# A change to a kernel

A Trainium2 kernel in Tile for eight cores. Each change is traced through the code before it is run; then its result is given, and at the end why.

## The inputs

From the reference program:

~~~python
kernel_name = 'mk_seq_preln_d1_jaxref_r4_d149d0'
~~~

The reference program's inputs, by name, type and shape, before any split over the cores:

~~~text
L0_attn_x: bfloat16 [4, 2048, 256]
L0_attn_in_proj_w: bfloat16 [4, 1024, 256]
L0_attn_conv_w: bfloat16 [4, 512, 4]
L0_attn_conv_b: bfloat16 [4, 512]
L0_attn_x_proj_w: bfloat16 [4, 48, 512]
L0_attn_dt_proj_w: bfloat16 [4, 512, 16]
L0_attn_dt_proj_b: bfloat16 [4, 512]
L0_attn_A_log: bfloat16 [4, 512, 16]
L0_attn_D_skip: bfloat16 [4, 512]
L0_attn_out_proj_w: bfloat16 [4, 256, 512]
L0_attn_ln_w: bfloat16 [4, 256]
L0_attn_ln_b: bfloat16 [4, 256]
L0_ffn_w_gate: bfloat16 [704, 256]
L0_ffn_w_up: bfloat16 [704, 256]
L0_ffn_w_down: bfloat16 [256, 704]
~~~

## The kernel

This version passes the check below. Parts that the changes do not touch are left out, as marked.

~~~python
import numpy as np
import concourse.bass as bass
import concourse.tile as tile
from concourse import mybir
from concourse.libnrt import PhysicalAddress, get_dma_mask_from_physical
F = mybir.dt.float32
BF = mybir.dt.bfloat16
I32 = mybir.dt.int32
AF = mybir.ActivationFunctionType
OP = mybir.AluOpType
AX = mybir.AxisListType
P, T, NL, NC, NS = 128, 512, 4, 4, 16
EPS = 1e-5
PRE = "L0_attn_"
def input_shard_spec():
    return {
        "L0_attn_x": (("core_a", "core_b"), None, None),
        "L0_attn_conv_w": (None, "hbm", None),
        "L0_attn_conv_b": (None, "hbm"),
        "L0_attn_x_proj_w": (None, None, "hbm"),
        "L0_attn_dt_proj_w": (None, "hbm", None),
        "L0_attn_dt_proj_b": (None, "hbm"),
# ... lines 23 to 28 left out
class K:
    def __init__(self, tc, ins, out):
        self.tc, self.nc, self.ins, self.out = tc, tc.nc, ins, out
        self.now = self.pet = self.poolt = 0.0
        self.g = -NU
    def a(self, n):
        return self.ins[PRE + n]
    def pe_use(self, us, ready=0.0):
        self.pet = max(self.pet, self.now, ready) + us
        return self.pet + 0.3
    def room(self, lim=1.2):
        yield
        while self.pet > self.now + lim:
            yield
    def until(self, t):
        yield
        while self.now < t:
            yield
def pair_send(k, dst, src, sem):
    n = 16
    for arm in k.tc.SwitchCoreId([mybir.EngineType.Pool], n=128):
        me = arm.pa.phys
        pd = me ^ 1
        pa = PhysicalAddress.from_phys(pd)
        mask = get_dma_mask_from_physical(me, pd)
        assert bin(mask).count("1") == n
        k.cc.remote_dma(dst, src(arm.logical % 2) if callable(src) else src, remote_sem=sem, pid=pa.pnc, routing_id=pa.rid, dma_engine_mask=mask)
    return n
def rstd_small(k, mv, nt, res, sm):
    nc = k.nc
    v = sm.tile([P, nt], F, name="ln_v")
    nc.vector.tensor_scalar(v[:], mv[:, :, 1], EPS, None, OP.add)
    w = sm.tile([P, nt], F, name="ln_w_")
    nc.vector.tensor_scalar(w[:], mv[:, :, 1], -0.5, -0.5 * EPS, OP.mult, OP.add)
    yield
    hi = sm.tile([P, nt], I32, name="ln_i")
    nc.vector.tensor_scalar(hi[:], v[:].bitcast(I32), 1, None, OP.logical_shift_right)
    yield
    r = sm.tile([P, nt], F, name="ln_r")
    nc.vector.tensor_scalar(r[:].bitcast(I32), hi[:], -1.0, float(0x5F3759DF), OP.mult, OP.add)
    k.now += 0.35
    for _ in range(3):
        yield
        q = sm.tile([P, nt], F, name="ln_q")
# ... lines 73 to 76 left out
        r2 = sm.tile([P, nt], F, name="ln_r")
# ... lines 78 to 80 left out
    nm = sm.tile([P, nt], F, name="ln_nm")
    nc.vector.scalar_tensor_tensor(nm[:], mv[:, :, 0], -1.0, r[:], OP.mult, OP.mult)
    res += [r, nm]
def ln_tokens(k, srcs, dsts, sm=None, split=False):
    nc, sm = k.nc, sm or k.sm
    nt = len(srcs)
    mv = sm.tile([P, nt, 2], F, name="ln_mv")
    st = sm.tile([P, nt, 6], F, name="ln_st")
# ... lines 89 to 99 left out
    yield from k.until(t)
    for j, (x, d) in enumerate(zip(srcs, dsts)):
        if split and j % 2:
            nc.vector.tensor_scalar(d, x, r[:, j : j + 1], nm[:, j : j + 1], OP.mult, OP.add)
        else:
            nc.scalar.activation(d, x, AF.Identity, bias=nm[:, j : j + 1], scale=r[:, j : j + 1])
    yield from k.until(t + 0.4 * nt + 0.3)
MAGIC = 1.5 * 2**22
def pause(n):
    for _ in range(n):
        yield
def quant(k, x, out, nb, B, np_=P):
    nc = k.nc
    V = nc.vector
    W = B.W
    n = nb * 16
    us = lambda f: setattr(k, "now", k.now + f * n / 960.0 + 0.1)
    b3 = lambda ap: ap.rearrange("p (b e) -> p b e", e=16)
    am = B.sm.tile([P, 44], F, name="q_am")[:np_, :nb]
    V.tensor_reduce(am, b3(x), AX.X, OP.max, apply_absolute_value=True)
    us(1)
    yield
    sc = B.sm.tile([P, 44], F, name="q_sc")[:np_, :nb]
    V.tensor_scalar(sc, am, (1.0 + 4e-7) / 6.0, 1e-12, OP.mult, OP.max)
    yield
    iv = B.sm.tile([P, 44], F, name="q_iv")[:np_, :nb]
    V.reciprocal(iv, sc)
    yield
    us(0.4)
    yield
    t, m = (z[:np_, :n] for z in B.tmp())
    W.tensor_tensor(b3(t), b3(x), iv.unsqueeze(2).to_broadcast([np_, nb, 16]), OP.mult)
    us(1)
    yield
    V.tensor_scalar(m.bitcast(I32), t.bitcast(I32), 0x7F800000, None, OP.bitwise_and)
    yield
    V.tensor_scalar(m, m, 1.0, MAGIC, OP.max, OP.mult)
    us(1)
    yield
    V.tensor_tensor(t, t, m, OP.add)
    us(1)
    yield
    V.tensor_tensor(t, t, m, OP.subtract)
    us(1)
    yield
    if len(out.shape) == 3:
        j = out.shape[1]
        sj = sc.rearrange("p (j b) -> p j b", j=j).unsqueeze(3).to_broadcast([np_, j, nb // j, 16])
        W.tensor_tensor(
            out.rearrange("p j (b e) -> p j b e", e=16), t.rearrange("p (j b e) -> p j b e", j=j, e=16), sj, OP.mult
        )
    else:
        W.tensor_tensor(b3(out), b3(t), sc.unsqueeze(2).to_broadcast([np_, nb, 16]), OP.mult)
    us(1)
    yield
def load_small(k):
    nc = k.nc
    casts = []
    def ld(name, shape, src, eng, swap=False):
        t = k.cp.tile(shape, BF, name=name + "_b")
        if swap:
            eng.dma_start(out=t[:, :, 0], in_=src[:, :, 0])
            eng.dma_start(out=t[0:64, :, 1], in_=src[64:128, :, 1])
            eng.dma_start(out=t[64:128, :, 1], in_=src[0:64, :, 1])
        else:
            eng.dma_start(out=t[:], in_=src)
        f = k.cp.tile(shape, F, name=name)
        casts.append(lambda: nc.gpsimd.tensor_copy(f[:], t[:]))
        return f
    with nc.allow_non_contiguous_dma(reason="small parameter loads"):
        k.convw = ld("convw", [P, NL, 2, 4], k.a("conv_w").rearrange("l (b p) k -> p l b k", p=P), nc.scalar)
        k.cbr = k.cp.tile([P, 256], BF, name="cbr")
        for lo, hi, so in ((0, 128, 0), (128, 192, 192), (192, 256, 128)):
            nc.scalar.dma_start(out=k.cbr[0:97:32, lo:hi], in_=k.a("conv_b")[:, so : so + hi - lo])
        k.ones = k.cp.tile([P, T], BF, name="ones")
        nc.vector.memset(k.ones[:], 1.0)
        k.dtb = ld("dtb", [P, NL, 2], k.a("dt_proj_b").rearrange("l (b p) -> p l b", p=P), nc.gpsimd, True)
        k.alog = ld("alog", [P, NL, 2, NS], k.a("A_log").rearrange("l (b p) n -> p l b n", p=P), nc.scalar, True)
        k.dsk = ld("dsk", [P, NL, 2], k.a("D_skip").rearrange("l (b p) -> p l b", p=P), nc.gpsimd, True)
        k.lnw = ld("lnw", [P, NL, 2], k.a("ln_w").rearrange("l (b p) -> p l b", p=P), nc.gpsimd)
        k.lnb = ld("lnb", [P, NL, 2], k.a("ln_b").rearrange("l (b p) -> p l b", p=P), nc.gpsimd)
        for n in ("lnw", "lnb"):
            t = k.cp.tile([P, 256], BF, name=n + "3")
            nc.gpsimd.dma_start(out=t[:], in_=k.a(n[:2] + "_" + n[2:])[NL - 1, :].unsqueeze(0).to_broadcast([P, 256]))
            setattr(k, n + "3", t)
    return casts
def make_A(k):
    nc = k.nc
    V = nc.vector
    n = NL * 2 * NS
    fl = lambda t: t[:].rearrange("p l b n -> p (l b n)")
    v = fl(k.alog)
    LOG2E = 1.4426950408889634
    L_HI = 0.693145751953125
    L_LO = 1.42860682030941723212e-6
    M0 = 1.5 * 2**23
    kf2 = k.fs.tile([P, 704], F, name="q_t")
# ... lines 197 to 200 left out
    r2 = k.fs.tile([P, 704], F, name="q_m")
# ... lines 202 to 214 left out
    k.A = k.cp.tile([P, NL, 2, NS], F, name="A_neg")
    V.tensor_tensor(fl(k.A), p, ki.bitcast(F), OP.mult)
def weight_loads(k, l):
    nc = k.nc
    st = k.wst
    inw, ow = k.a("in_proj_w"), k.a("out_proj_w")
    half = k.half
    wi_n = k.lp.tile([P, 4, 256], BF, name="wi_n")
    for g in range(2):
        nc.sync.dma_start(
            out=wi_n[:, 2 * g : 2 * g + 2, :],
            in_=inw[l, bass.ds(half * 256 + g * 512, 256), :].rearrange("(b p) m -> p b m", p=P),
        )
    wo_n = k.lp.tile([P, 2, 512], BF, name="wo_n")
    nc.sync.dma_start(out=wo_n[:, :, 0:256], in_=ow[l, :, bass.ds(half * 256, 256)].rearrange("(b p) i -> p b i", p=P))
    nc.sync.dma_start(out=wo_n[:, :, 256:512], in_=ow[l, :, bass.ds(256 - half * 256, 256)].rearrange("(b p) i -> p b i", p=P))
    xp_n = st.tile([48, 256], BF, name="xp_n")
    for lo, hi, so in ((0, 128, 0), (128, 192, 192), (192, 256, 128)):
        nc.sync.dma_start(out=xp_n[:, lo:hi], in_=k.a("x_proj_w")[l][:, so : so + hi - lo])
    dw_n = st.tile([P, 2, 16], BF, name="dw_n")
    dws = k.a("dt_proj_w")[l].rearrange("(b p) r -> p b r", p=P)
    nc.sync.dma_start(out=dw_n[:, 0], in_=dws[:, 0])
    nc.sync.dma_start(out=dw_n[0:64, 1], in_=dws[64:128, 1])
    nc.sync.dma_start(out=dw_n[64:128, 1], in_=dws[0:64, 1])
    k.stage[l] = (wi_n, wo_n, xp_n, dw_n)
def layer_weights(k, l):
    nc = k.nc
    w = k.W[l] = {}
    wp = k.wp
    wi_n, wo_n, xp_n, dw_n = k.stage.pop(l)
    w["wi"] = wp.tile([P, 2, 512], F, name="wi", bufs=1)
    for m in range(2):
        ps = k.pm.tile([P, 512], BF, name="mm")
        for b in range(4):
            nc.tensor.transpose(ps[:, b * P : (b + 1) * P], wi_n[:, b, m * P : (m + 1) * P], k.idb[:])
        yield
        nc.scalar.copy(w["wi"][:, m, :], ps[:])
    w["xp"] = wp.tile([P, 2, 48], F, name="xp", bufs=1)
    ps = k.pm.tile([P, 512], BF, name="mm")
# ... lines 254 to 259 left out
    for lo, hi, f in ((0, 16, 0.5), (16, 32, 0.25), (32, 48, 0.5)):
        nc.scalar.mul(w["xp"][:, :, lo:hi], pv[:, :, lo:hi], f)
    w["dw"] = wp.tile([16, 256], F, name="dw", bufs=1)
    nc.scalar.copy(w["dw"][:], ps[:16, 128:384])
    yield
    w["cw"] = wp.tile([P, 2, 4, P], F, name="cw", bufs=1)
    for b in range(2):
        for j in range(4):
            cw = w["cw"][:, b, j, :]
            if l == 0:
                nc.vector.tensor_scalar(cw, k.idf[:], k.convw[:, l, b, j : j + 1], None, OP.mult)
            else:
                nc.scalar.activation(cw, k.idf[:], AF.Copy, scale=k.convw[:, l, b, j : j + 1])
                if j % 2:
                    yield
    w["D"] = wp.tile([P, 2, P], F, name="dD")
# ... lines 276 to 279 left out
def out_weights(k, l):
    nc = k.nc
    w = k.W[l]
    wo_n = w["wo_n"]
    w["wo"] = k.wp.tile([P, 4, 256], F, name="wo", bufs=1)
    for g in range(2):
        ps = k.pm.tile([P, 512], BF, name="mm")
        for kk in range(2):
            kb = 2 * g + kk
            for ob in range(2):
                nc.tensor.transpose(
                    ps[:, kk * 256 + ob * P : kk * 256 + ob * P + P], wo_n[:, ob, kb * P : (kb + 1) * P], k.idb[:]
                )
        yield from k.until(k.pe_use(0.4))
        nc.scalar.mul(w["wo"][:, 2 * g : 2 * g + 2, :].rearrange("p a b -> p (a b)"), ps[:], 0.5)
    yield
def stage_ln0(k, c):
    nc = k.nc
    xb = k.lp.tile([P, 4, 256], BF, name="xbot")
    nc.sync.dma_start(out=xb[:], in_=k.a("x")[0, c * T : (c + 1) * T, :].rearrange("(j p) m -> p j m", p=P))
    if c:
        yield from k.until(k.now + 3.0)
    xh = k.hp.tile([P, 4, 256], F, name="xhat")
    yield from ln_tokens(k, [xb[:, j, :] for j in range(4)], [xh[:, j, :] for j in range(4)], split=c == 0)
    xT = k.xp.tile([P, 2, T], F, name="xT")
    k.xT[0, c] = xT
    for m in range(2):
        ps = k.pm.tile([P, T], F, name="mm")
        for j in range(4):
            nc.tensor.transpose(ps[:, j * P : (j + 1) * P], xh[:, j, m * P : (m + 1) * P], k.idf[:])
        yield from k.until(k.pe_use(0.6))
        if c == 0 and m == 0:
            nc.vector.tensor_copy(xT[:, m, :], ps[:])
        else:
            nc.scalar.copy(xT[:, m, :], ps[:])
    yield
def halves(ap):
    return ap.rearrange("p (h t) -> p h t", h=2)
def stage_A(k, l, c):
    nc = k.nc
    w, xT = k.W[l], k.xT[l, c]
    xs = k.xs
    if c == 0:
        nc.gpsimd.memset(xs[:, :, 0:3], 0.0)
    else:
        nc.gpsimd.tensor_copy(xs[:, :, 0:3], xs[:, :, T : T + 3])
    zs = k.ap.tile([P, 2, 2, 256], F, name="zs", bufs=3)
    xc = k.ap.tile([P, 2, T], F, name="xc")
    def proj(b):
        ps = k.pm.tile([P, T], F, name="mm")
        for m in range(2):
            nc.tensor.matmul(ps[:], w["wi"][:, m, b * P : (b + 1) * P], xT[:, m, :], start=m == 0, stop=m == 1)
        return ps
    def conv(out):
        ps = [k.pm.tile([P, T], F, name="mm") for _ in range(2)]
        for b in range(2):
            lr = slice(32 * l, 32 * l + 1)
            nc.tensor.matmul(
                ps[b][:], k.cbr[lr, b * P : (b + 1) * P], k.ones[lr, :], start=True, stop=False, tile_position=(32 * l, 0)
            )
        for j in range(4):
            if j:
                yield from k.room(1.0)
            k.pe_use(1.15)
            for b in range(2):
                for r in (0, 64):
                    cc = r if b == 0 else 64 - r
                    nc.tensor.matmul(
                        ps[b][cc : cc + 64],
                        w["cw"][r : r + 64, b, j, r : r + 64],
                        xs[r : r + 64, b, j : j + T],
                        start=False,
                        stop=j == 3,
                        tile_position=(r, cc),
                    )
        out += ps
    def tanh(dst, ps):
        nc.scalar.activation(dst, halves(ps[:]), AF.Tanh, scale=0.5)
    def gate(dst, ps):
        nc.vector.scalar_tensor_tensor(dst, dst, 1.0, halves(ps[:]), OP.add, OP.mult)
    def gate2(dst, ps):
        gate(dst, ps)
        k.now += 0.6
    p0 = proj(0)
    t0 = k.pe_use(2.1)
    yield from k.room()
    p1 = proj(1)
    t1 = k.pe_use(2.1)
    yield from k.until(t0)
    nc.scalar.copy(xs[:, 0, 3 : T + 3], p0[:])
    yield from k.until(t1)
    nc.scalar.copy(xs[:, 1, 3 : T + 3], p1[:])
    def z_first():
        yield from k.room()
        p2 = proj(2)
        t2 = k.pe_use(2.1)
        yield from k.until(t2)
        tanh(zs[:, :, 0, :], p2)
        yield from k.until(t2 + 1.0)
        gate2(zs[:, :, 0, :], p2)
    def z_second():
        yield from k.room()
        p3 = proj(3)
        t3 = k.pe_use(2.1)
        yield from k.until(t3)
        tanh(zs[:, :, 1, :], p3)
        yield from k.until(t3 + 0.9)
        gate2(zs[:, :, 1, :], p3)
    i = l * NC + c
    if i:
        yield from z_first()
    cv = []
    yield from conv(cv)
    p0, p1 = cv
    tc_ = k.pet + 0.3
    yield from k.until(tc_)
    tanh(halves(xc[:, 0, :]), p0)
    tanh(halves(xc[:, 1, :]), p1)
    t0 = k.now + 0.9
    yield from k.until(t0)
    gate2(halves(xc[:, 0, :]), p0)
    yield from k.until(t0 + 0.6)
    gate2(halves(xc[:, 1, :]), p1)
    yield from k.room()
    ps = k.pm.tile([P, T], F, name="mm")
    for b in range(2):
        nc.tensor.matmul(ps[:48], w["xp"][:, b, :], xc[:, b, :], start=b == 0, stop=b == 1)
    tx = k.pe_use(2.1)
    if i:
        yield from z_second()
    yield from k.until(tx)
    dp = k.ap.tile([48, T], F, name="dblp", bufs=1)
    nc.scalar.copy(dp[:], ps[:48])
    yield from k.until(max(k.now, tx) + 0.9)
    n = pair_send(k, k.dbl_r[i][:, :], dp[:], k.sems[2 * i])
    k.cc.wait_inc(k.sems[2 * i], n, acquire=[k.dbl_r[i][:, :]])
    k.act[i] = dict(zs=zs, xc=xc, dp=dp)
    if i == 0:
        k.z_late = (z_first, z_second)
def stage_B(k, l, c):
    nc = k.nc
    i = l * NC + c
    w, s = k.W[l], k.act[i]
    dr = k.ap.tile([P, T], F, name="dblr", bufs=1)[:48]
    nc.sync.dma_start(out=dr, in_=k.dbl_r[i][:, :])
    yield from k.until(k.now + 6.0)
    db = s["dp"]
    nc.vector.tensor_tensor(db[:], dr, db[:], OP.add)
    k.now += 0.6
    yield
    nc.sync.dma_start(out=k.bc_d[i][:, :], in_=db[16:48, :])
    de = k.ap.tile([P, 2, T], F, name="delta")
    du = k.ap.tile([P, 2, T], F, name="du")
    pss = []
    t = []
    for b in range(2):
        ps = k.pm.tile([P, T], F, name="mm")
        nc.tensor.matmul(ps[:], w["dw"][:, b * P : (b + 1) * P], db[:16, :], start=True, stop=True)
        t.append(k.pe_use(1.1))
        pss.append(ps)
    for b in range(2):
        yield from k.until(t[b])
        nc.scalar.activation(de[:, b, :], pss[b][:], AF.Softplus, bias=k.dtb[:, l, b : b + 1])
    s["bc"] = {}
    yield from k.until(k.now + 2.5)
    nc.vector.tensor_tensor(du[:], de[:], s["xc"][:], OP.mult)
    k.now += 1.1
    s.update(de=de, du=du)
    while i and k.g < (i - 1) * NU + 11:
        yield
    yield from k.room()
    ps = k.pm.tile([P, T], F, name="mm")
    for j in range(4):
        nc.tensor.transpose(ps[:, j * 48 : (j + 1) * 48], db[:, j * P : (j + 1) * P], k.idf[:48, :48])
    yield from k.until(k.pe_use(0.4))
    bT = s["bT"] = k.ap.tile([P, 4, 16], F, name="bT", bufs=1)
    nc.scalar.copy(bT[:], ps[:, :192].rearrange("p (j n) -> p j n", n=48)[:, :, 16:32])
    duT = s["duT"] = k.ap.tile([P, 4, 256], F, name="duT", bufs=1)
    for g in range(2):
        yield from k.room()
        ps = k.pm.tile([P, T], F, name="mm")
        for j in range(2):
            for b in range(2):
                tt = slice((2 * g + j) * P, (2 * g + j + 1) * P)
                nc.tensor.transpose(ps[:, j * 256 + b * P : j * 256 + b * P + P], du[:, b, tt], k.idf[:])
        yield from k.until(k.pe_use(0.5))
        nc.scalar.copy(duT[:, 2 * g : 2 * g + 2, :].rearrange("p j m -> p (j m)"), ps[:])
    yield
def bc_load(k, i, q):
    nc = k.nc
    if q >= 8:
        i, q = i + 1, q - 8
    if i >= NL * NC:
        return
    Bt = None
    Ct = k.bp.tile([P, 2, T], F, name="Ct")
    if q not in pe_pairs(i):
        Bt = k.bp.tile([P, 2, T], F, name="Bt", bufs=2)
        nc.sync.dma_start(out=Bt[:], in_=k.bc_d[i][2 * q : 2 * q + 2, :].unsqueeze(0).to_broadcast([P, 2, T]))
    nc.sync.dma_start(out=Ct[:], in_=k.bc_d[i][16 + 2 * q : 18 + 2 * q, :].unsqueeze(0).to_broadcast([P, 2, T]))
    k.act[i]["bc"][q] = (Bt, Ct)
NU = 16
POOL_B0 = (1, 3, 5, 9, 11, 14)
POOL_B = (1, 4, 8, 11, 14)
def pe_pairs(i):
    return (1, 3, 6) if i else (3, 6)
class Scan:
    def __init__(self, k):
        self.k = k
        self.dA, self.dB, self.hc, self.y, self.done, self.bd = {}, {}, {}, {}, {}, {}
        self.want, self.sub = 2 * pe_pairs(0)[0], 0
        self.first = 1
        self.N = NL * NC * NU
    def loc(self, g):
        i, u = divmod(g, NU)
        return i, u, u // 2, u % 2
    def exps(self, g):
        if g >= self.N:
            return
        k, nc = self.k, self.k.nc
        i, u, q, b = self.loc(g)
        s, l = k.act[i], i // NC
        dA = k.sp.tile([P, 2, T], F, name="dA", bufs=9)
        for e in range(2):
            n = 2 * q + e
            nc.scalar.activation(dA[:, e, :], s["de"][:, b, :], AF.Exp, scale=k.A[:, l, b, n : n + 1])
        self.dA[g] = dA
    def scaled(self, g, ops=8):
        k, nc = self.k, self.k.nc
        for _ in range(ops):
            t = self.want
            if t >= self.N or g < self.first:
                return
            i, u, q, b = self.loc(t)
            s = k.act[i]
            e, j = divmod(self.sub, 4)
            if j == 0:
                self.bd[t, e] = k.bp.tile([P, 4, 256], F, name="bd", bufs=2)
            n = 2 * q + e
            nc.scalar.activation(
                self.bd[t, e][:, j, :], s["duT"][:, j, :], AF.Copy, scale=s["bT"][:, j, n : n + 1]
            )
            self.sub += 1
            if self.sub == 8:
                self.sub = 0
                at = [2 * q for q in pe_pairs(i)]
                n = at.index(u) + 1
                self.want = i * NU + (at[n] if n < len(at) else NU + 2 * pe_pairs(i + 1)[0])
                self.first = max(t, self.want - 5)
    def turned(self, g):
# ... lines 530 to 532 left out
        i, u, q, b = self.loc(g)
        if q not in pe_pairs(i):
            return
        self.dB[g] = []
        for e in range(2):
            bd = self.bd[g - b, e]
            ps = k.pm.tile([P, T], F, name="mm")
            for j in range(4):
                nc.tensor.transpose(ps[:, j * P : (j + 1) * P], bd[:, j, b * P : (b + 1) * P], k.idf[:])
            self.dB[g].append(ps[:])
        k.pe_use(1.0)
    def bmul(self, g, pool):
        if g >= self.N:
            return
        k, nc = self.k, self.k.nc
        i, u, q, b = self.loc(g)
        if g in self.dB or q in pe_pairs(i):
            return
        if pool and (u not in (POOL_B if i else POOL_B0) if i <= NL * NC - NC else k.poolt > k.now + 5.0):
            return
        s = k.act[i]
        Bt = s["bc"][q][0]
        dB = k.sp.tile([P, 2, T], F, name="dB")
        eng = nc.gpsimd if pool else nc.vector
        if pool:
            k.poolt = max(k.poolt, k.now) + 2.3
        else:
            k.now += 1.14
        eng.tensor_tensor(dB[:], Bt[:], s["du"][:, b, :].unsqueeze(1).to_broadcast([P, 2, T]), OP.mult)
        self.dB[g] = [dB[:, e, :] for e in range(2)]
    def scan(self, g, slot):
        k, nc = self.k, self.k.nc
        i, u, q, b = self.loc(g)
        c = i % NC
        h, dB = self.dA.pop(g), self.dB.pop(g)
        for e in range(2):
            n = 2 * q + e
            init = 0.0 if c == 0 else k.st[:, b, n : n + 1]
            nc.vector.tensor_tensor_scan(h[:, e, :], h[:, e, :], dB[e], init, OP.mult, OP.add)
            k.now += 1.18
            slot()
            if e == 0:
                self.turned(g + 2)
        if c < NC - 1:
            nc.gpsimd.tensor_copy(k.st[:, b, 2 * q : 2 * q + 2], h[:, :, T - 1])
        eng = nc.vector if g == self.N - 1 else nc.gpsimd
        eng.tensor_tensor(h[:], h[:], k.act[i]["bc"][q][1][:], OP.mult)
        k.poolt = max(k.poolt, k.now) + (2.5 if c < NC - 1 else 2.3)
        self.hc[g] = h
        self.done[g] = k.poolt
    def ysum(self, g):
        if g < 0:
            return
        k, nc = self.k, self.k.nc
        i, u, q, b = self.loc(g)
        if b == 0:
            return
        s, w = k.act[i], k.W[i // NC]
        if q == 0:
            self.y[i] = [k.py.tile([P, T], F, name=f"y{z}") for z in range(2)]
        Y = self.y[i]
        hc = [self.hc.pop(g - 1), self.hc.pop(g)]
        def quads(lhs, rhs, start, stop):
            for b in range(2):
                for r in (0, 64):
                    cc = r if b == 0 else 64 - r
                    nc.tensor.matmul(
                        Y[b][cc : cc + 64],
                        lhs(b)[r : r + 64, r : r + 64],
                        rhs(b)[r : r + 64],
                        start=start,
                        stop=stop,
                        tile_position=(r, cc),
                    )
        if q == 0:
            quads(lambda b: w["D"][:, b, :], lambda b: s["xc"][:, b, :], True, False)
        k.pe_use(3.2 if q == 0 else 2.1, self.done.pop(g))
        for e in range(2):
            quads(lambda b: k.idf, lambda b: hc[b][:, e, :], False, q == 7 and e == 1)
    def gate(self, i):
        if i < 0:
            return
        zs = self.k.act[i]["zs"]
        for b in range(2):
            self.k.nc.vector.tensor_tensor(zs[:, :, b, :], halves(self.y[i][b][:]), zs[:, :, b, :], OP.mult)
            self.k.now += 0.6
def half_x(k, l, c):
    hx = k.hp.tile([P, 4, 256], F, name="xhat")
    k.nc.sync.dma_start(out=hx[:, 0:2, :], in_=k.xT[l, c][:, :, bass.ds(k.half * 256, 256)])
    return hx
def half_y(k, l, c):
    nc = k.nc
    i = l * NC + c
    ysel = k.ap.tile([P, 4, 256], F, name="yo", bufs=1)
    nc.sync.dma_start(
        out=ysel[:, 0:2, :], in_=k.act[i]["zs"][:, bass.ds(k.half, 1)].rearrange("p h b t -> p (h b) t")
    )
    nc.sync.dma_start(out=ysel[:, 2:4, :], in_=k.y_r[i][:, :].rearrange("p (b t) -> p b t", b=2))
    return ysel
def stage_E(k, l, c):
    nc = k.nc
    i = l * NC + c
    w, s, xT = k.W[l], k.act[i], k.xT[l, c]
    y = s["zs"]
    yield from k.until(k.now + 1.0)
    n = pair_send(
        k,
        k.y_r[i][:, :],
        lambda h: y[:, 1 - h].rearrange("p b t -> p (b t)"),
        k.sems[2 * i + 1],
    )
    k.cc.wait_inc(k.sems[2 * i + 1], n, acquire=[k.y_r[i][:, :]])
    if l == NL - 1:
        k.last_queue.append(c)
        return
    hx = half_x(k, l, c)
    yield from k.until(k.now + 3.0)
    ysel = half_y(k, l, c)
    xsel, xh = hx[:, 0:2, :], hx[:, 2:4, :]
    yield from k.until(k.now + 4.0)
    ps = k.pe.tile([P, 2, 256], F, name="mm")
    yield from out_proj(k, w, ps, ysel, xsel)
    yield from ln_tokens(k, [ps[:, j, :] for j in range(2)], [xh[:, j, :] for j in range(2)])
    yield from k.room()
    ps = k.pe.tile([P, 2, 256], F, name="mm")
    for m in range(2):
        for j in range(2):
            nc.tensor.transpose(ps[:, m, j * P : (j + 1) * P], xh[:, j, m * P : (m + 1) * P], k.idf[:])
    yield from k.until(k.pe_use(1.1))
    nh = xsel
    for m in range(2):
        nc.scalar.activation(nh[:, m, :], ps[:, m, :], AF.Identity, bias=k.lnb[:, l, m : m + 1], scale=k.lnw[:, l, m : m + 1])
    yield from k.until(k.now + 2.0)
    hs = bass.ds(k.half * 256, 256)
    ho = bass.ds(256 - k.half * 256, 256)
    nx = k.xp.tile([P, 2, T], F, name="xT")
    k.xT[l + 1, c] = nx
    sem = k.sems[2 * NL * NC + NC + 1 + i]
    n = pair_send(k, k.x_r[i][:, :], nh.rearrange("p b t -> p (b t)"), sem)
    k.cc.wait_inc(sem, n, acquire=[k.x_r[i][:, :]])
    nc.sync.dma_start(out=nx[:, :, hs], in_=nh)
    nc.sync.dma_start(out=nx[:, :, ho], in_=k.x_r[i][:, :].rearrange("p (b t) -> p b t", b=2))
    yield
    if c == NC - 1:
        yield from out_weights(k, l + 1)
def out_proj(k, w, ps, ysel, xsel):
    nc = k.nc
    for j in range(2):
        yield from k.room()
        tk = slice(j * P, (j + 1) * P)
        for kb in range(4):
            if kb == 2:
                k.pe_use(1.05)
                yield from k.room(1.0)
            nc.tensor.matmul(ps[:, j, :], ysel[:, kb, tk], w["wo"][:, kb, :], start=kb == 0, stop=False)
        for m in range(2):
            nc.tensor.matmul(ps[:, j, m * P : (m + 1) * P], xsel[:, m, tk], k.idf[:], start=False, stop=m == 1)
        t = k.pe_use(1.6)
    yield from k.until(t)
def ffn_weights(k):
    nc = k.nc
    mine = k.lp.tile([P, 2, 704], BF, name="hb")[:].rearrange("p a b -> p (a b)").bitcast(F)[:, :480]
    nc.gpsimd.memset(mine, 0.0)
    md = mine[:, 352:480].bitcast(BF)
    gs = k.lp.tile([P, 704], F, name="g_s")
    gb = gs[:, 256:512].bitcast(BF).rearrange("p (a b) -> p a b", a=2)
    db = gs[:, 512:600].bitcast(BF)
    wf = gs[:, 0:256]
    nc.sync.dma_start(out=gb[:88, 0, :], in_=k.ins["L0_ffn_w_gate"][:, :])
    nc.sync.dma_start(out=gb[:88, 1, :], in_=k.ins["L0_ffn_w_up"][:, :])
    for c in range(4):
        nc.sync.dma_start(out=db[32 * c : 32 * c + 32, :], in_=k.ins["L0_ffn_w_down"][:, 176 * c : 176 * c + 176])
    yield
    for g in range(2):
        nc.scalar.copy(wf[:88], gb[:88, g, :])
        yield
        yield from quant(k, wf[:88], wf[:88], 16, Temps(k), 88)
        ps = k.pe.tile([P, T], F, name="mm")
        for m in range(2):
            nc.tensor.transpose(ps[:, m * 88 : (m + 1) * 88], wf[:88, m * P : (m + 1) * P], k.idf[:88, :88])
        yield
        nc.scalar.copy(mine[:, g * 176 : (g + 1) * 176], ps[:, :176])
    nc.scalar.copy(wf[:, :176], db)
    yield
    yield from quant(k, wf[:, :176], db, 11, Temps(k), P)
    ps = k.pe.tile([P, T], BF, name="mm")
    for h in range(2):
        nc.tensor.transpose(ps[:88, h * P : (h + 1) * P], db[:, h * 88 : (h + 1) * 88], k.idb[:])
    yield
    nc.scalar.copy(md[:88, :], ps[:88, :256])
    yield
    yield
    yield
    k.mine = mine
def ffn_gather(k):
    inc = k.cc.remote_dma_broadcast_einops(k.fw[:], k.mine, remote_sem=k.sems[2 * NL * NC + NC], repeat="R p f -> S p R f")
    k.cc.wait_inc(k.sems[2 * NL * NC + NC], inc, acquire=[k.fw[:]])
    yield
def last_x(k, c):
    nc = k.nc
    hx = half_x(k, NL - 1, c)
    xb = k.lp.tile([P, 4, 256], BF, name="xbot")[:, 0:2, :]
    nc.sync.dma_start(
        out=xb,
        in_=k.a("x")[0, bass.ds(k.half * 256 + c * T, 256), :].rearrange("(j p) m -> p j m", p=P),
    )
    return hx, xb
class Temps:
    def __init__(self, k):
        self.k, self.sm, self.W = k, k.sm, k.nc.vector
    def tmp(self):
        return [self.k.fs.tile([P, 704], F, name=n)[:] for n in ("q_t", "q_m")]
class Steady(Temps):
    def __init__(self, k, ysel):
        super().__init__(k)
        self.pre, self.post = k.pm, k.pe
        self.ys = ysel[:].rearrange("p a b -> p (a b)")
        self.t = k.xp.tile([P, 2, T], F, name="xT")[:].rearrange("p a b -> p (a b)")
        self.sm = self
        self.ffn = False
    def tile(self, shape, dtype, name):
        pool = self.k.sm2 if name.startswith("q_") and not self.ffn else self.k.sm
        return pool.tile(shape, dtype, name=name)
    def x4(self):
        return self.t[:, 0:512]
    def h0(self):
        t = self.k.lp.tile([P, 4, 256], BF, name="wi_n")
        return t[:].rearrange("p a b -> p (a b)").bitcast(F)
    def hqT(self):
        return self.t[:, 512:1024]
    def ot(self):
        return self.t[:, 512:768].bitcast(BF).rearrange("p (j m) -> p j m", m=256)
    def gs(self, z):
        if z:
            return self.k.xp.tile([P, 2, T], F, name="xT")[:].rearrange("p a b -> p (a b)")[:, 0:704]
        return self.k.lp.tile([P, 704], F, name="g_s")[:]
    def hb(self):
        return self.k.lp.tile([P, 2, 704], BF, name="hb")[:]
    def hbT(self):
        return self.k.lp.tile([P, 2, 512], BF, name="wo_n")[:].rearrange("p a (r m) -> p (a r) m", m=P)
    def tmp(self):
        if self.ffn:
            return super().tmp()
        return self.ys[:, 0:512], self.ys[:, 512:1024]
class Tail:
    def __init__(self, k, j):
        self.k, self.sm, self.at = k, self, 704
        self.W = k.nc.gpsimd if j else k.nc.vector
        self.pre = self.post = k.pm
        names = ("dA", "dB", "dA", "dA", "dA" if j else "dB")
        bufs = {"dA": 9}
        self.t = [
            k.sp.tile([P, 2, T], F, name=n, bufs=bufs.get(n, 3))[:].rearrange("p a b -> p (a b)") for n in names
        ]
    def tile(self, shape, dtype, name):
        n = int(np.prod(shape[1:]))
        ap = self.t[3][:, self.at : self.at + n].bitcast(dtype)
        self.at += n
        assert self.at <= 1024
        return ap.rearrange("p (a b) -> p a b", a=shape[1]) if len(shape) == 3 else ap
    def x4(self):
        return self.t[0][:, 0:256]
    def h0(self):
        return self.t[0][:, 256:512]
    def hqT(self):
        return self.t[0][:, 512:768]
    def ot(self):
        return self.t[0][:, 768:896].bitcast(BF).rearrange("p (j m) -> p j m", m=256)
    def gs(self, z):
        return self.t[1][:, 0:704]
    def hb(self):
        return self.t[2][:, 0:352].bitcast(BF).rearrange("p (j m) -> p j m", j=1)
    def hbT(self):
        return self.t[2][:, 512:1024].bitcast(BF).rearrange("p (r m) -> p r m", r=8)
    def tmp(self):
        return [self.t[3][:, :704], self.t[4][:, :704]]
def both(*gens):
    gens = list(gens)
    while gens:
        for g in list(gens):
            if next(g, StopIteration) is StopIteration:
                gens.remove(g)
        if gens:
            yield
def bank(k, pool):
    return pool.tile([P, T], F, name="mm")
def tok(t):
    return t.rearrange("p (j m) -> p j m", m=256)
def last_pre(k, js, ysel, hx, xb, B):
    nc = k.nc
    w = k.W[NL - 1]
    nj, j0 = len(js), js[0]
    js_ = range(nj)
    yield from k.room()
    ps = bank(k, B.pre)
    pv = tok(ps[:])
    for jj, j in enumerate(js):
        tk = slice(j * P, (j + 1) * P)
        for kb in range(4):
            nc.tensor.matmul(pv[:, jj, :], ysel[:, kb, tk], w["wo"][:, kb, :], start=kb == 0, stop=kb == 3)
            if kb == 1:
                for m in range(2):
                    nc.tensor.matmul(pv[:, jj, m * P : (m + 1) * P], hx[:, m, tk], k.idf[:], start=False, stop=False)
        td = k.pe_use(2.7)
        yield from k.room()
    yield from k.until(td)
    x4 = B.x4t = tok(B.x4())
# ... lines 840 to 853 left out
    hqT = B.hqTt = B.hqT().rearrange("p (m t) -> p m t", m=2)
    yield from k.room()
    ps = bank(k, B.pre)
    for m in range(2):
        for j in js_:
            lo = m * nj * P + j * P
            nc.tensor.transpose(ps[:, lo : lo + P], hv[:, j, m * P : (m + 1) * P], k.idf[:])
    yield from k.until(k.pe_use(0.53 * nj))
    nc.scalar.copy(hqT, ps[:, : 2 * nj * P].rearrange("p (m t) -> p m t", m=2))
    yield from k.until(k.now + 0.3)
def last_post(k, nj, B):
# ... lines 865 to 868 left out
    def up(lo, off, j):
        pg = bank(k, B.post)
        for m in range(2):
            nc.tensor.matmul(
                pg[:, :352].rearrange("p (r c) -> p r c", r=4),
                hqT[:, m, j * P : (j + 1) * P],
                k.fw[:, lo // 88 : lo // 88 + 4, off + m * 88 : off + m * 88 + 88],
                start=m == 0,
                stop=m == 1,
            )
        return pg
    def glu(z, part):
# ... lines 881 to 883 left out
        for lo, j in part:
            yield from k.room()
            pg.append(up(lo, 0, j))
            td = k.pe_use(1.5)
        yield from k.until(td)
        for z in range(2):
            nc.scalar.activation(gj[z], pg[z][:, :352], AF.Silu)
        pg = []
        for lo, j in part:
            yield from k.room()
            pg.append(up(lo, 176, j))
            td = k.pe_use(1.5)
        yield from k.until(td + 0.3)
        for z in range(2):
# ... lines 898 to 901 left out
    if nj == 2:
        yield from glu(0, [(0, j) for j in js_])
        yield from both(quant(k, B.g[0], hb[:, :, 0:352], 44, B), glu(1, [(352, j) for j in js_]))
        yield from quant(k, B.g[1], hb[:, :, 352:704], 44, B)
    else:
        yield from glu(0, [(0, 0), (352, 0)])
        yield from quant(k, B.g[0], hb[:, 0, :], 44, B)
    def down(j):
        hbT = B.hbT()
        ps = bank(k, B.post)[:].bitcast(BF).rearrange("p (r m) -> p r m", r=8)
        for r in range(8):
            nc.tensor.transpose(ps[:88, r, :], hb[:, j, r * 88 : r * 88 + 88], k.idb[:])
        yield from k.until(k.pe_use(0.5))
        nc.scalar.copy(hbT[:88], ps[:88])
        yield from k.until(k.now + 0.7)
        yield from k.room()
        po = bank(k, B.post)
        fd = k.fw[:, :, 352:480].bitcast(BF)
        for r in range(8):
# ... lines 921 to 927 left out
            )
        yield from k.until(k.pe_use(1.2))
        nc.vector.tensor_tensor(ot[:, j, :], po[:, :256], x4[:, j, :], OP.add)
        k.now += 0.3
# ... lines 932 to 934 left out
def put_out(k, c, j0, ot, ev, sem, wait=False):
# ... lines 936 to 941 left out
    for j in range(nj):
        for hf in range(2):
            t0 = c * T + hf * 256 + (j0 + j) * P
            nc.sync.dma_start(
                out=k.out[:, t0 : t0 + P, :],
                in_=ev[:, :, j * 256 : (j + 1) * 256].rearrange("(b hf) p m -> hf b p m", hf=2)[hf],
            )
def kernel(tc, ins, outs):
# ... lines 950 to 952 left out
    with ExitStack() as es:
        pool = lambda n, b, **kw: es.enter_context(tc.tile_pool(name=n, bufs=b, **kw))
# ... lines 955 to 960 left out
        k.hp = pool("xhat", 1)
        k.ap = pool("acts", 2)
        k.bp = pool("bc", 3)
        k.sp = pool("scan", 3)
# ... lines 965 to 967 left out
        k.py = pool("py", 1, space=bass.MemoryType.PSUM)
        k.pe = k.pm
        k.act, k.xT, k.W, k.stage = {}, {}, {}, {}
        nst = NL * NC
        k.dbl_r = [nc.dram_tensor(f"dblr{i}", [48, T], F) for i in range(nst)]
        k.y_r = [nc.dram_tensor(f"yr{i}", [P, T], F) for i in range(nst)]
        k.bc_d = [nc.dram_tensor(f"bcd{i}", [32, T], F) for i in range(nst)]
        k.x_r = [nc.dram_tensor(f"xr{i}", [P, 512], F) for i in range(nst - NC)]
        k.ev = [nc.dram_tensor(f"ev{c}", [8, P, 512], BF) for c in range(NC - 1)]
        k.ev_t = [nc.dram_tensor(f"evt{j}", [8, P, 256], BF) for j in range(2)]
        k.fw = k.cp.tile([P, 8, 480], F, name="fw")
        k.st = k.cp.tile([P, 2, NS], F, name="state")
        k.xs = k.cp.tile([P, 2, T + 3], F, name="xs")
        k.idf = k.cp.tile([P, P], F, name="idf")
        k.idb = k.cp.tile([P, P], BF, name="idb")
# ... lines 983 to 990 left out
        with tc.collective(replica_groups=[list(range(8))], shared_outs=shared, sems=3 * nst + 2) as cc:
            k.cc, k.sems = cc, cc.sems
            with tc.manual_schedule():
                def run(gen):
                    for _ in gen:
                        k.now += 0.5
# ... lines 997 to 1002 left out
                w0 = layer_weights(k, 0)
                for n, _ in enumerate(ln0):
                    k.now += 0.5
                    if n < 3:
# ... lines 1007 to 1010 left out
                next(fw)
                def rest():
                    yield from fw
                    yield from k.until(k.now + 2.0)
                    yield from ffn_gather(k)
                def front(i):
                    l, c = divmod(i, NC)
                    if i == 1:
                        yield from stage_ln0(k, 1)
                        ln0_ready.append(1)
                    elif i >= NC and c == 0:
                        yield from layer_weights(k, l)
                    yield from stage_A(k, l, c)
                    yield
                    yield from stage_B(k, l, c)
                ln0_ready = []
                fr = [front(1), 4]
                for stage in (stage_A, stage_B):
                    for _ in stage(k, 0, 0):
                        k.now += 0.5
                        next(fw if stage is stage_A else fr[0], None)
                sc = Scan(k)
                bc_load(k, 0, 0)
                bc_load(k, 0, 1)
                def ln0s():
                    while not ln0_ready:
                        yield
                    for c in (2, 3):
                        yield from stage_ln0(k, c)
                def late():
                    for z in k.z_late:
                        yield from z()
                    yield from out_weights(k, 0)
                active = []
                k.last_queue = []
                post_queue = []
                def pres():
                    for c in range(NC):
                        hx, xb = last_x(k, c)
                        while not k.last_queue:
                            yield
                        k.last_queue.pop(0)
                        if c < NC - 1:
                            yield from k.until(k.now + 3.0)
                        ysel = half_y(k, NL - 1, c)
                        yield from k.until(k.now + 4.0)
                        if c < NC - 1:
                            B = Steady(k, ysel)
                            yield from last_pre(k, (0, 1), ysel, hx, xb, B)
                            post_queue.append((c, B))
                            continue
                        def chain(j):
                            B = Tail(k, j)
                            if j:
                                yield from k.until(k.now + 6.0)
                            yield from last_pre(k, (j,), ysel, hx, xb, B)
                            yield from last_post(k, 1, B)
                            yield from put_out(k, c, j, B.ot(), k.ev_t[j][:, :, :], k.sems[2 * nst + c if j else -1])
                        yield from both(chain(0), chain(1))
                def posts():
                    for c in range(NC - 1):
                        while not post_queue:
                            yield
                        c, B = post_queue.pop(0)
                        B.ffn = True
                        yield from last_post(k, 2, B)
                        yield from put_out(k, c, 0, B.ot(), k.ev[c][:, :, :], k.sems[2 * nst + c], c < NC - 2)
                posting = []
                def slot(bump=0.0, only=None):
                    k.now += bump + (0.1 if posting else 0.0)
                    for r in range(max([gen[1] for gen in active], default=0)):
                        for gen in [only] if only else list(active):
                            if gen[1] > r and gen in active and next(gen[0], StopIteration) is StopIteration:
                                active.remove(gen)
                for g in (0, 1):
                    sc.exps(g)
                    sc.bmul(g, True)
                sc.bmul(0, False)
                for g in range(sc.N):
                    i, u = divmod(g, NU)
                    if u == 0:
                        if i == 0:
                            active += [fr, [late(), 1], [rest(), 1], [ln0s(), 1]]
                        if i % NC == 2 and i + 2 < nst:
                            weight_loads(k, i // NC + 1)
                    if u == 12 and i + 1 < nst:
                        k.g = g
                        while fr in active:
                            slot(0.3, fr if 1 < i < NL * NC - 4 else None)
                        if i + 2 < nst:
                            fr = [front(i + 2), 4 if i < 2 else 3]
                            active.append(fr)
                    if u % 2 == 0:
                        bc_load(k, i, u // 2 + 2)
                    sc.exps(g + 2)
                    k.g = g
                    w = sc.want - g
                    sc.scaled(g, 8 if w <= 2 else 3 if sc.want - sc.first < 5 else 2)
                    sc.bmul(g + 2, True)
                    sc.bmul(g + 1, False)
                    slot()
                    sc.scan(g, slot)
                    if u == 2:
                        sc.gate(i - 1)
                    sc.ysum(g - 1)
                    if u == 2 and i > 0:
                        active.append([stage_E(k, *divmod(i - 1, NC)), 1])
                        if i == nst - NC + 1:
                            active += [[pres(), 3], [posts(), 3]]
                            posting.append(1)
                sc.ysum(sc.N - 1)
                sc.gate(nst - 1)
                active.append([stage_E(k, NL - 1, NC - 1), 1])
                while active:
                    slot(0.3)
~~~

## The check

Each version is built for the chip and then run in the instruction-level simulator with its race detector on. The run must end, and the outputs must be finite and agree with the reference within bounds. A version can fail by a data race, a semaphore race, a deadlock, NaN or inf, wrong values, a read of memory that it has not written, or a refusal by the build. The simulator fills memory that was never written with NaN and refuses most reads of bytes that still belong to an earlier tile. Tile gives a tile its slot at its first write; tiles of one tag take their slots in the order in which the code first writes them, while other ready work may be reordered; a deadlock over slots is found when the kernel is built.

## Change 1, to the kernel above

~~~diff
--- before.py
+++ after.py
@@ -291,7 +291,7 @@
                     ps[:, kk * 256 + ob * P : kk * 256 + ob * P + P], wo_n[:, ob, kb * P : (kb + 1) * P], k.idb[:]
                 )
         yield from k.until(k.pe_use(0.4))
-        nc.scalar.mul(w["wo"][:, 2 * g : 2 * g + 2, :].rearrange("p a b -> p (a b)"), ps[:], 0.5)
+        nc.scalar.copy(w["wo"][:, 2 * g : 2 * g + 2, :].rearrange("p a b -> p (a b)"), ps[:])
     yield
 def stage_ln0(k, c):
     nc = k.nc
@@ -369,33 +369,25 @@
     nc.scalar.copy(xs[:, 0, 3 : T + 3], p0[:])
     yield from k.until(t1)
     nc.scalar.copy(xs[:, 1, 3 : T + 3], p1[:])
-    def z_first():
-        yield from k.room()
-        p2 = proj(2)
-        t2 = k.pe_use(2.1)
-        yield from k.until(t2)
-        tanh(zs[:, :, 0, :], p2)
-        yield from k.until(t2 + 1.0)
-        gate2(zs[:, :, 0, :], p2)
-    def z_second():
-        yield from k.room()
-        p3 = proj(3)
-        t3 = k.pe_use(2.1)
-        yield from k.until(t3)
-        tanh(zs[:, :, 1, :], p3)
-        yield from k.until(t3 + 0.9)
-        gate2(zs[:, :, 1, :], p3)
+    def z_all():
+        ps = []
+        for b in range(2):
+            yield from k.room()
+            ps.append(proj(2 + b))
+            t = k.pe_use(2.1)
+        yield from k.until(t)
+        for b in range(2):
+            nc.scalar.activation(zs[:, :, b, :], halves(ps[b][:]), AF.Silu)
+        yield
     i = l * NC + c
-    if i:
-        yield from z_first()
     cv = []
     yield from conv(cv)
     p0, p1 = cv
-    tc_ = k.pet + 0.3
+    tc_ = k.pet + (1.6 if i else 0.3)
     yield from k.until(tc_)
     tanh(halves(xc[:, 0, :]), p0)
     tanh(halves(xc[:, 1, :]), p1)
-    t0 = k.now + 0.9
+    t0 = k.now + (1.6 if i else 0.9)
     yield from k.until(t0)
     gate2(halves(xc[:, 0, :]), p0)
     yield from k.until(t0 + 0.6)
@@ -405,8 +397,6 @@
     for b in range(2):
         nc.tensor.matmul(ps[:48], w["xp"][:, b, :], xc[:, b, :], start=b == 0, stop=b == 1)
     tx = k.pe_use(2.1)
-    if i:
-        yield from z_second()
     yield from k.until(tx)
     dp = k.ap.tile([48, T], F, name="dblp", bufs=1)
     nc.scalar.copy(dp[:], ps[:48])
@@ -415,14 +405,26 @@
     k.cc.wait_inc(k.sems[2 * i], n, acquire=[k.dbl_r[i][:, :]])
     k.act[i] = dict(zs=zs, xc=xc, dp=dp)
     if i == 0:
-        k.z_late = (z_first, z_second)
+        k.z_late = (z_all,)
+    else:
+        k.act[i]["proj"] = proj
 def stage_B(k, l, c):
     nc = k.nc
     i = l * NC + c
     w, s = k.W[l], k.act[i]
     dr = k.ap.tile([P, T], F, name="dblr", bufs=1)[:48]
     nc.sync.dma_start(out=dr, in_=k.dbl_r[i][:, :])
-    yield from k.until(k.now + 6.0)
+    t = k.now + 6.0
+    z = []
+    if i:
+        for b in range(2):
+            yield from k.room()
+            z.append(s["proj"](2 + b))
+            tz = k.pe_use(2.1)
+            if i > NL * NC - NC or i == 1:
+                yield from k.until(tz)
+                nc.scalar.activation(s["zs"][:, :, b, :], halves(z.pop()[:]), AF.Silu)
+    yield from k.until(t)
     db = s["dp"]
     nc.vector.tensor_tensor(db[:], dr, db[:], OP.add)
     k.now += 0.6
@@ -440,11 +442,19 @@
     for b in range(2):
         yield from k.until(t[b])
         nc.scalar.activation(de[:, b, :], pss[b][:], AF.Softplus, bias=k.dtb[:, l, b : b + 1])
+    for b, ps in enumerate(z):
+        nc.scalar.activation(s["zs"][:, :, b, :], halves(ps[:]), AF.Silu)
     s["bc"] = {}
     yield from k.until(k.now + 2.5)
     nc.vector.tensor_tensor(du[:], de[:], s["xc"][:], OP.mult)
     k.now += 1.1
     s.update(de=de, du=du)
+    if i:
+        yield from turn_du(k, i)
+def turn_du(k, i):
+    nc = k.nc
+    s = k.act[i]
+    db, du = s["dp"], s["du"]
     while i and k.g < (i - 1) * NU + 11:
         yield
     yield from k.room()
@@ -454,7 +464,7 @@
     yield from k.until(k.pe_use(0.4))
     bT = s["bT"] = k.ap.tile([P, 4, 16], F, name="bT", bufs=1)
     nc.scalar.copy(bT[:], ps[:, :192].rearrange("p (j n) -> p j n", n=48)[:, :, 16:32])
-    duT = s["duT"] = k.ap.tile([P, 4, 256], F, name="duT", bufs=1)
+    duT = k.ap.tile([P, 4, 256], F, name="duT", bufs=1)
     for g in range(2):
         yield from k.room()
         ps = k.pm.tile([P, T], F, name="mm")
@@ -464,6 +474,7 @@
                 nc.tensor.transpose(ps[:, j * 256 + b * P : j * 256 + b * P + P], du[:, b, tt], k.idf[:])
         yield from k.until(k.pe_use(0.5))
         nc.scalar.copy(duT[:, 2 * g : 2 * g + 2, :].rearrange("p j m -> p (j m)"), ps[:])
+    s["duT"] = duT
     yield
 def bc_load(k, i, q):
     nc = k.nc
@@ -512,6 +523,8 @@
                 return
             i, u, q, b = self.loc(t)
             s = k.act[i]
+            if "duT" not in s:
+                return
             e, j = divmod(self.sub, 4)
             if j == 0:
                 self.bd[t, e] = k.bp.tile([P, 4, 256], F, name="bd", bufs=2)
@@ -658,7 +671,7 @@
     for m in range(2):
         for j in range(2):
             nc.tensor.transpose(ps[:, m, j * P : (j + 1) * P], xh[:, j, m * P : (m + 1) * P], k.idf[:])
-    yield from k.until(k.pe_use(1.1))
+    yield from k.until(k.pe_use(1.1) + 2.0)
     nh = xsel
     for m in range(2):
         nc.scalar.activation(nh[:, m, :], ps[:, m, :], AF.Identity, bias=k.lnb[:, l, m : m + 1], scale=k.lnw[:, l, m : m + 1])
@@ -705,7 +718,7 @@
     yield
     for g in range(2):
         nc.scalar.copy(wf[:88], gb[:88, g, :])
-        yield
+        yield from k.until(k.now + 2.5 * g)
         yield from quant(k, wf[:88], wf[:88], 16, Temps(k), 88)
         ps = k.pe.tile([P, T], F, name="mm")
         for m in range(2):
@@ -1024,7 +1037,7 @@
                     yield
                     yield from stage_B(k, l, c)
                 ln0_ready = []
-                fr = [front(1), 4]
+                fr = [front(1), 6]
                 for stage in (stage_A, stage_B):
                     for _ in stage(k, 0, 0):
                         k.now += 0.5
@@ -1090,7 +1103,8 @@
                     i, u = divmod(g, NU)
                     if u == 0:
                         if i == 0:
-                            active += [fr, [late(), 1], [rest(), 1], [ln0s(), 1]]
+                            du0 = [turn_du(k, 0), 2]
+                            active += [du0, fr]
                         if i % NC == 2 and i + 2 < nst:
                             weight_loads(k, i // NC + 1)
                     if u == 12 and i + 1 < nst:
@@ -1102,6 +1116,10 @@
                             active.append(fr)
                     if u % 2 == 0:
                         bc_load(k, i, u // 2 + 2)
+                    if g == 3:
+                        while du0 in active:
+                            slot(0.3, du0)
+                        active += [[late(), 1], [rest(), 1], [ln0s(), 1]]
                     sc.exps(g + 2)
                     k.g = g
                     w = sc.want - g
@@ -1114,7 +1132,7 @@
                         sc.gate(i - 1)
                     sc.ysum(g - 1)
                     if u == 2 and i > 0:
-                        active.append([stage_E(k, *divmod(i - 1, NC)), 1])
+                        active.append([stage_E(k, *divmod(i - 1, NC)), 2])
                         if i == nst - NC + 1:
                             active += [[pres(), 3], [posts(), 3]]
                             posting.append(1)
~~~

### Trace

**1. Hunks in order.**
- `out_weights`: the factor 0.5 on `wo` is dropped.
- `stage_A`: `z_first`/`z_second` (tanh plus gate) become `z_all` (Silu), for i = 0 only. Waits become 1.6. `proj` is stored in `k.act[i]`. This touches `zs`, tag `mm`, `wi` and `xT`.
- `stage_B`: z projections for i > 0 run inside the 6 us wait. Silu is immediate for i = 1 and i > 12, and otherwise follows the Softplus.
- `turn_du` is split off; `s["duT"]` is set at its end.
- `scaled`: returns if `duT` is missing.
- `stage_E`: waits 2.0 us more and runs 2 steps per slot.
- `ffn_weights`: a longer pause.
- Main loop: `fr` gets 6 steps, `du0` is added and drained at g = 3, and `late`, `rest` and `ln0s` start there.

**2. Scale of the gate.** Before, `tanh` with scale 0.5 followed by `(t + 1) * z` gave 2·silu(z), and `wo` carried 0.5. Now `AF.Silu` gives silu(z) and `wo` is a plain copy. The readers of `wo` are `out_proj` and the printed matmul of `last_pre`; both multiply it by `ysel`, which comes from `zs` and from the peer's `zs` (`y_r`). The residual passes through `k.idf`, not `wo`. The x path still doubles `xc` and keeps its 0.5/0.25 factors on `xp`. All three writers of silu(z) into `zs` changed together (`z_all`, the immediate Silu, the late Silu), so the products agree.

**3. Shapes and names.** `zs[:, :, b, :]` is [128, 2, 256] and `halves(ps)` is [128, 2, 256]. ScalarE may read PSUM and write SBUF, and Silu is already used in `glu`. With immediate Silu, `z.append` then `z.pop()` leaves `z` empty, so the later `enumerate(z)` does nothing. For i = 2..12 it holds two tiles, b = 0 and 1. `t` is a float until `k.until(t)` and becomes a list only afterwards. `proj` enters `k.act[i]` before `stage_B` starts.

**4. Does the late `proj` read the right weights and x?** `wi` has bufs=1. Layer l+1's `layer_weights` runs in the front of i = 4(l+1), while `front(i)` ends with `stage_B(i)` and the u = 12 drain finishes it before the next front is appended. The z matmuls of (l, 3) are therefore traced before the new `wi` writes. For i = 0, `late` starts at g = 3 and has dozens of slots before layer 1. `xT[l, c]` is still read afterwards by `half_x`, which already kept it alive.

**5. Is `zs` complete before its readers?** `sc.gate(i - 1)` runs at u = 2 of the next block. For i > 0, `stage_B` is drained at u = 12 of block i − 1. For i = 0, `z_all` starts at g = 3 and the gate comes at g = 18: 15 units of three slots each, for a few microseconds of waits. `out_weights(k, 0)` follows in `late`, and `stage_E(0)` reads `wo` only after its 1 + 3 + 4 us of waits beyond g = 18. First writes of `zs` come later than before, so bufs=3 is under less pressure.

**6. `duT` for i = 0.** Does `turned(6)` find `bd[6, e]`? It is called in `scan(4)`. At g = 3 `while du0 in active` drains it, so `duT` exists. `scaled(3)` has w = 3 and want − first = 6 − 1 = 5, so at least 2 ops. `scaled(4)` has w = 2, so 8 ops; even starting at `sub` = 0 that completes both e = 0 and e = 1. It then sets want = 12, first = 7. `scaled(4)` precedes `scan(4)`; both keys exist.
In a later block, i = 1 has want = 18 and first = 13, and the drain at g = 12 has completed `turn_du(1)`, whose gate `k.g < 11` is open by then. The guard does not starve it.

**7. `dp`, bufs=1, with `turn_du(0)` now beside `front(1)`.** Could `stage_A(1)` write its `dp` ahead of the transposes of `dp(0)` in the code? `du0` stands before `fr` in `active` and takes its first `db` transposes at the first free room. `front(1)` still needs ln0's tail, p0/p1 (4.2 us), the conv (4.6 us) and the `xp` product (2.1 us), each behind the same PE clock. The transposes therefore come first, and Tile orders the later write behind them. `du` and `xc` have two slots and only blocks 0 and 1 are live.

**8. `duT` and `bT` reuse, bufs=1.** The last reader in block i − 1 is `scaled` for u = 12, finished by g = 10 (8 ops at w = 2). `while i and k.g < (i - 1) * NU + 11` holds the new write until after it.

**9. PSUM slots, tag `mm`.** The pool's bufs line is left out. `y0` and `y1` take two of eight banks, so at most six remain. In a middle block, `stage_B` can hold z0, z1 and two `dw` tiles, `stage_E` one, and `turned` up to four: more than six at worst. Does that close a cycle? z0 and z1 are released by Silu traced after both `dw` matmuls, so a blocked `dw` must wait on another holder, at worst a `turned` tile. That tile is freed by the next scan, whose exps were traced two units earlier, so nothing on ScalarE behind `dw` is needed. The DVE product `du`, which does depend on `dw`, comes after `until(t[b])` and a further 2.5 us, past about two scans of 1.18 us. The next scans thus stand before it on the queue.

**10. The drain at u = 12, where no scan is traced.** `turned(12)` and `turned(13)` may hold four banks there. If `dw` came inside the drain with z0 and z1 held, no bank would be left and a cycle would form. For i = 2..12, the front starts at u = 12 of block i − 2 and has a whole block, some 45 us; `stage_A` is shorter without z, and `stage_B` needs roughly 15 us. Only `turn_du` should remain, one bank at a time. For i = 1, started late, and i > 12, Silu is immediate, so z holds one bank and releases it before `dw`. Four turned plus two `dw` make six. At i = 0, `late` and the others could add to that, but they begin at g = 3 and are mostly done by g = 12. This margin rests on counts of `k.now` that partly lie in unseen lines.

**11. Remaining places.** Pauses in `ffn_weights` and `stage_E` only move code. `rest` and `ln0s` start three units later; xT[0, 2] is needed by `front(2)` only after g = 12, and the i = 0 drain runs every generator. No semaphore index changed.

**12. Weighing.** No value, name or ordering fault is found. The riskiest access is the pair of z banks held across the `dw` matmuls; the `if i > NL * NC - NC or i == 1` release and the intervening scans appear to close it. The forecast is a pass, with a slot deadlock as the main alternative.

Verdict before the run: it passes the check (chance of passing: 70 in 100).

### Result

The version passed the check.

## Why change 1 passed

A near version deadlocked:

~~~text
concourse.bass_interp.DeadlockException: Deadlock detected!
Tile mm_1147 (needed by I-1148, InstMatmult from kernel.py::439) is waiting for a slot of tag 'mm' (without tag= or offset=, a tile's tag is its name) of pool 'pmm' (bufs=6); all of that tag's slots are held by mm_1078, mm_1093, mm_1102, mm_1107, mm_1127, mm_1132.
Tile Ct_1269 (needed by I-1270, InstDMACopy from kernel.py::490) is waiting for a slot of tag 'Ct' (without tag= or offset=, a tile's tag is its name) of pool 'bc' (bufs=3); all of that tag's slots are held by Ct_1083, Ct_1216, Ct_878.
If the tiles on a line above must be live at the same time, raise bufs= for their tag or give some of them another tag.
[cut]
~~~

From that version to this one:

~~~diff
--- before.py
+++ after.py
@@ -422,5 +422,5 @@
             z.append(s["proj"](2 + b))
             tz = k.pe_use(2.1)
-            if i > NL * NC - NC:
+            if i > NL * NC - NC or i == 1:
                 yield from k.until(tz)
                 nc.scalar.activation(s["zs"][:, :, b, :], halves(z.pop()[:]), AF.Silu)
~~~

The weak spot is the six `mm` banks while `stage_B(1)` is traced. In the near version both z tiles of i = 1 stay held until the Silu behind the Softplus. The message blames a matmul at the line of `nc.tensor.matmul(ps[:], w["dw"]...`: `mm_1147` finds all six slots of `pmm` taken. `mm_1102`/`mm_1107` and `mm_1127`/`mm_1132` each lie five ids apart, a tile plus four transposes, so they are likely two `turned` calls; `mm_1078` and `mm_1093` are likely z0 and z1.

The likely place is the drain `while fr in active`, where no scan is traced. The `du` product then precedes the scan that would free the `turned` banks. It needs the Softplus, which needs `dw`, which needs a bank. The `Ct` line is likely the same stall, since its slots also wait for scans.

The clause `or i == 1` emits Silu after each projection, so each z bank is released by work traced before `dw`: four `turned` plus two `dw` fill exactly six. The bufs count and the deadlock come from the message, the ordering from the code.

On a chip. No chip run of this version is shown, and a pass in the simulator leaves that open.

The trace in hindsight. The forecast was right. Step 10 decided it: it described the cycle of four `turned` banks plus z0 and z1, and named the immediate Silu for i = 1 as the release; the near version's message shows six held slots in that pattern. Step 9 took "at most six" from the bank total with the pool line left out; the message confirms bufs=6. Its claim that about two scans precede `du`, and step 10's that the generators started at g = 3 are "mostly done by g = 12" and that only `turn_du` should remain at the drain for i = 2 to 12, were estimates of `k.now`. The pass settles that this build finds no slot cycle, without showing those margins.

To carry over. When a change holds PSUM tiles across later matmuls that share their tag, count the live tiles where a generator is drained without its consumer being traced, and, if they fill all of the tag's slots, check that some tile's release does not wait, by data or by its engine's order, on the matmul needing the next slot.
